# A change to a kernel

A Trainium2 kernel in raw Bass. Each change is traced through the code before it is run; then its result is given, and at the end why.

## The inputs

From the reference program:

~~~python
kernel_name = 'mk_seq_preln_d1_jaxref_r8_3629d3'
~~~

The reference program's inputs, by name, type and shape:

~~~text
L0_attn_x: float32 [8, 512, 128]
L0_attn_norm_w: float32 [128]
L0_attn_W_in: float32 [512, 128]
L0_attn_conv_w: float32 [256, 1, 4]
L0_attn_conv_b: float32 [256]
L0_attn_W_dt: float32 [256, 256]
L0_attn_b_dt: float32 [256]
L0_attn_W_B: float32 [16, 256]
L0_attn_W_C: float32 [16, 256]
L0_attn_A_log: float32 [256, 16]
L0_attn_D_param: float32 [256]
L0_attn_W_out: float32 [128, 256]
L0_attn_residual_scale: float32 []
L0_ffn_Wg: float32 [128, 16]
L0_ffn_w1: float32 [16, 128, 512]
L0_ffn_w2: float32 [16, 512, 128]
~~~

## The kernel

This version passes the check below. Parts that the changes do not touch are left out, as marked.

~~~python
from contextlib import ExitStack
import concourse.bass as bass
from concourse import mybir
ALU = mybir.AluOpType
ACT = mybir.ActivationFunctionType
AX_X = mybir.AxisListType.X
F32 = mybir.dt.float32
BF16 = mybir.dt.bfloat16
I32 = mybir.dt.int32
P = 128
SEG = 10
SLOT = SEG + 1
SPW = 6
HALF = 3
WIN = SPW * SEG
COLS = WIN + 1
TAPS = 4
GRID = WIN + TAPS
RING = 3
LNK = 6
EPS_LN, EPS_RMS = 1e-5, 1e-6
NO_TOKEN = 65536.0
MAX_NORM = 20.0
def at_least(eng, sem, n):
    if isinstance(n, int) and n <= 0:
        return
    eng.wait_ge(sem, n)
def mamba_moe(nc, x, norm_w, W_in, conv_w, conv_b, W_dt, b_dt, W_B, W_C, A_log, D_param, W_out,
              residual_scale, Wg, w1, w2, out):
    B, T, DM = x.shape
    DI, NST = A_log.shape
    E, _, F = w1.shape
    H = DI // P
    RH = NST * B
    ROWS = H * RH
    NSEG = (T + SEG - 1) // SEG
    NWIN = (NSEG + SPW - 1) // SPW
    TILES = B * GRID // P
    TOK = B * T
    NT = TOK // P
    CAP = (TOK + E - 1) // E
    FC = F // P
    CT = CAP // P
    assert DM == P and TILES * P == 512 and CAP == 256 and NWIN == 9 and B * SEG * H == 160
    BS = B * SEG
    GRAN = [(0, 82), (82, 128), (128, 210), (210, ROWS)]
    NG = len(GRAN)
    SQROW = 208
    SQC = H * NST + 1
    CP0 = 8
    CGRP = [(0, 6), (6, CP0)]
    NP = NST - CP0
    WHOLE = [0, 1, 2, 3, 4, 5, 6, 7, 15, 16, 17, 18, 19, 20, 30, 31]
    HALVES = [k for k in range(H * NST) if k not in WHOLE]
    PARTS = 3
    BROW = 2 * 32 + 1
    with ExitStack() as ctx:
        def sb(name, shape, dt=F32):
            return ctx.enter_context(nc.sbuf_tensor(name, shape, dt))
        def sem(name):
            return ctx.enter_context(nc.semaphore(name))
        def dram(name, shape):
            return nc.dram_tensor(name, shape, F32, kind="Internal").ap()
# ... lines 64 to 71 left out
        ident = sb("ident", [P, P])
        sel = sb("sel", [P, B, B])
        ones_w = sb("ones_w", [P, P])
        ones_b = sb("ones_b", [PARTS * CP0, P], BF16)
        wT = sb("wT", [P, 18, P])
# ... lines 77 to 134 left out
        ps = ctx.enter_context(nc.psum_tensor("ps", [P, 8, 512], F32))
        CBANK = (3, 4)
        YB, PA, PB = 5, 6, 7
        FCOL = H * BS
        NCOL = FCOL + B
        LCOL = NCOL + SQC
        def cols(t, hf):
            return t[:, hf, :].rearrange("p (b c) -> p b c", b=B)
        def rows(t, r):
            return t[:, r, :].rearrange("p (r c) -> p r c", c=SLOT)
        def bank(k):
            return ps[:, k, :]
        def bankc(k):
            return ps[:, k, 0:B * COLS]
        def upper_half(t):
            return t.bitcast(BF16).rearrange("p (c two) -> p c two", two=2)[:, :, 1]
        def region(G):
            if G % 2:
                return ps[:, 2, :]
            return ps[:, 0:2, :].rearrange("p k c -> p (k c)")
# ... lines 155 to 191 left out
        N_SMALL = 5
        LAST_SEGS = NSEG - SPW * (NWIN - 1)
        LS = NSEG - 1
        LAST_STEPS = T - SEG * LS
        assert LAST_STEPS == 2
        last_done = sem("last_done"); cp_last = sem("cp_last")
        def steps(S):
            return LAST_STEPS if S == LS else SEG
        def residual(o):
            return (xx, xnb) if o == NWIN - 1 else (xxr, h2b)
        def turned(o):
            return xnT_h2 if o == NWIN - 1 else h2T
        def logits(o):
            return lg_last if o == NWIN - 1 else lgb
        def lg_place(o):
            if o < NWIN - 2:
                return YB, LCOL
            return (PB, CBANK[0])[o - NWIN + 2], 0
        def place_of(S):
            return S // SPW, S % SPW
# ... lines 212 to 216 left out
        NS = E * CT
        def take(area, start, *shape):
            n = 1
            for d in shape:
                n *= d
            flat = area[:, start:start + n]
            names = "abcd"[:len(shape)]
            pat = " ".join(names)
            sizes = {c: d for c, d in zip(names, shape)}
            return (flat if len(shape) == 1 else flat.rearrange(f"p ({pat}) -> p {pat}", **sizes)), start + n
        WR = 4
        LOK = 8
# ... lines 229 to 247 left out
        AHEAD = 7
        xTs, o = take(z, o, 2, CAP)
        hTs, _ = take(hf_, 0, 2, FC, CAP)
# ... lines 251 to 255 left out
        def half(o, n):
            t, o = take(dAf, o, n // 2)
            return t.bitcast(BF16), o
# ... lines 259 to 285 left out
        PRE, SLOTS, GATES = 0, 6, 7
# ... lines 287 to 300 left out
        def sp_tail(sp):
            sp.wait_ge(exp_done, NG * NSEG)
            def load_w1(e, k):
                sp.dma_start(w1s[:, k, :], w1[bass.ds(e, 1)].rearrange("o m f -> (o m) f")).then_inc(ld_w1[k], 16)
            def load_w2(e, k):
                sp.dma_start(w2s[:, k], w2[bass.ds(e, 1)].rearrange("o (c p) m -> (o p) c m", p=P)).then_inc(ld_w2[k], 16)
# ... lines 307 to 320 left out
            def gather(e):
                at_least(pool, xin_ready, e - WR + 1)
                at_least(pool, xxe_ready, e - WR + 1)
                for t in range(CT):
                    i = CT * e + t
                    pool.indirect_dma_start(xs[:, e % WR, t, :], None, rows_d,
                                            bass.IndirectOffsetOnAxis(ap=gidx[:, i:i + 1], axis=0),
                                            bounds_check=TOK - 1, oob_is_err=False).then_inc(gathered[e % WR], 16)
            def scatter(e):
                for t in range(CT):
                    i = CT * e + t
                    pool.indirect_dma_start(outr, bass.IndirectOffsetOnAxis(ap=sidx[:, i:i + 1], axis=0),
                                            fin[:, e % WR, t, :], None,
                                            bounds_check=TOK - 1, oob_is_err=False).then_inc(scattered[e % WR], 16)
# ... lines 335 to 351 left out
            def turn_in(e, q):
                act.wait_ge(xeT_done, e + 1)
                at_least(act, up_done, 2 * (e - 1))
                act.copy(xTs[:, q, :], ps[:, q, 0:CAP]).then_inc(xeT_ready, 1)
            def relu(e, q):
                act.wait_ge(up_done, 2 * e + 1)
                at_least(act, down_done, e - 1)
                act.activation(hTs[:, q, 0:2].rearrange("p c s -> p (c s)"), ps[:, 2 + 2 * q, :],
                               ACT.Relu).then_inc(relu_a, 1)
            def keep_xx(e, k):
                at_least(act, fin_made, e - WR + 1)
                act.copy(xxe[:, k], xs[:, k, :, DM:2 * DM]).then_inc(xxe_ready, 1)
            def take_in(e, k, loads):
                act.wait_ge(gathered[k], 16 * CT * loads)
                at_least(act, xeT_done, e - 1)
                act.copy(xin[:, k % 2], xs[:, k, :, 0:DM]).then_inc(xin_ready, 1)
# ... lines 368 to 389 left out
        def route_step(dve, n):
            def step(ins):
                n[0] += 1
                ins.then_inc(rt, 1)
                dve.wait_ge(rt, n[0])
            return step
# ... lines 396 to 452 left out
            def relu(e, q):
                dve.wait_ge(up_done, 2 * e + 2)
                at_least(dve, down_done, e - 1)
                dve.tensor_scalar(hTs[:, q, 2:4].rearrange("p c s -> p (c s)"), ps[:, 3 + 2 * q, :], 0.0, None,
                                  ALU.max).then_inc(relu_b, 1)
            def take_out(e, k, before):
                dve.wait_ge(down_done, e + 1)
                dve.wait_ge(xxe_ready, e + 1)
                at_least(dve, scattered[k], 16 * CT * before)
                for t in range(CT):
                    ins = dve.scalar_tensor_tensor(out=fin[:, k, t, :], in0=ps[:, 6 + k % 2, t * P:(t + 1) * P],
                                                   scalar=gs[:, bass.ds(CT * e + t, 1)], in1=xxe[:, k, t, :],
                                                   op0=ALU.mult, op1=ALU.add)
                ins.then_inc(fin_made, 1)
# ... lines 467 to 488 left out
        def pe_tail(pe):
            pe.wait_ge(tot_ready, 1)
            pe.matmul(ps[:, PRE, 0:E], tri[:], tot, start=True, stop=True).then_inc(pre_mm, 1)
            pe.wait_ge(hi_ready, 2)
            pe.wait_ge(places_in, 1)
# ... lines 494 to 499 left out
            def gates():
                pe.wait_ge(gtw_done, 3)
                for k in range(NT):
                    ins = pe.matmul(ps[:, GATES, 0:3 * NS], ohlo[:, k // LOK, :, k % LOK], gtw[:, :, :, k].rearrange("p f c -> p (f c)"),
                                    start=(k == 0), stop=(k == NT - 1))
                ins.then_inc(gates_done, 1)
            def turn(e, k):
                pe.wait_ge(xin_ready, e + 1)
                at_least(pe, xeT_ready, e - 1)
                for t in range(CT):
                    ins = pe.transpose(ps[:, k, t * P:(t + 1) * P], xin[:, k, t, :], ident[:])
                ins.then_inc(xeT_done, 1)
# ... lines 512 to 524 left out
            def down(e, k, loads):
                q = k
                pe.wait_ge(ld_w2[k], 16 * loads)
                pe.wait_ge(relu_a, e + 1)
                pe.wait_ge(relu_b, e + 1)
                at_least(pe, fin_made, e - 1)
                for t in range(CT):
                    for c in range(FC):
                        ins = pe.matmul(ps[:, 6 + q, t * P:(t + 1) * P], hTs[:, q, c, t * P:(t + 1) * P],
                                        w2s[:, k, c, :], start=(c == 0), stop=(c == FC - 1))
                ins.then_inc(down_done, 1)
# ... lines 536 to 562 left out
        def _(sp):
# ... lines 564 to 568 left out
            sp.dma_start(rs[:], residual_scale.unsqueeze(0).to_broadcast([P, 1])).then_inc(ld_small, 16)
            sp.dma_start(bdt[:], b_dt.rearrange("(k p) -> p k", p=P), allow_slow_non_contiguous=True).then_inc(ld_small, 16)
            sp.dma_start(dpar[:], D_param.rearrange("(k p) -> p k", p=P), allow_slow_non_contiguous=True).then_inc(ld_small, 16)
            sp.dma_start(z[:, 10 * P:14 * P].rearrange("p (j c) -> p j c", j=H),
                         W_dt.rearrange("(j p) c -> p j c", p=P)).then_inc(ld_wd, 16)
# ... lines 574 to 581 left out
            for q in range(2):
                sp.dma_start(cdg_d[q].rearrange("s k n c -> (s k n c)").rearrange("(p c) -> p c", p=12 * B),
                             cdg[0:12 * B].rearrange("p q c -> p (q c)")[:, 0:SPW * PARTS * CP0 * CP0 * BS // (12 * B)]).then_inc(st_cz, 16)
            def store_xx(v):
                sp.wait_ge(xx_made, v + 1)
                sp.dma_start(xx_d[v], xx[:].rearrange("p i m -> p (i m)")).then_inc(st_xx, 16)
            def store_b(v):
                sp.wait_ge(bsb_ready, v + 1)
                sp.dma_start(b_d[v].rearrange("s n c -> n s c"),
                             bsb[32:32 + NST].rearrange("p s b t -> p s (b t)")).then_inc(st_b, 16)
            def store_c(v):
                sp.wait_ge(cs_ready, v + 1)
                sp.dma_start(c_d[v].rearrange("s n c -> n s c"),
                             cs[CP0:NST, 0].rearrange("p (s c) -> p s c", c=BS)).then_inc(st_c, 16)
                at_least(sp, cb_done, 2 * SPW * (v - 1))
                if v == 0:
                    sp.wait_ge(st_cz, 32)
                sp.wait_ge(cs_split, 2 * (v + 1))
                for part in range(PARTS):
                    d = cdg_d[v % 2]
                    d = bass.AP(tensor=d.tensor, offset=d.offset + part * CP0 * CP0 * BS,
                                ap=[[(CP0 + 1) * BS, CP0], [PARTS * CP0 * CP0 * BS, SPW], [1, BS]])
                    sp.dma_start(d, cs[0:CP0, part].rearrange("p (s c) -> p s c", c=BS)).then_inc(st_cd, 16)
            def spread_b(S):
                w, s = place_of(S)
                at_least(sp, bm_done, H * (S - RING + 1))
                sp.wait_ge(st_b, 16 * (w + 1))
                sp.dma_start(bb[:, S % RING, :], b_d[w, s].rearrange("(o n) c -> o (n c)", o=1)
                             .to_broadcast([P, NST * BS])).then_inc(ld_bb[S % RING], 16)
            def load_cd(S):
                w, s = place_of(S)
                at_least(sp, cb_done, 2 * (S - 1))
                sp.wait_ge(st_cd, 16 * PARTS * (w + 1))
                sp.dma_start(cdg[0:PARTS * CP0, S % 2, :],
                             cdg_d[w % 2, s].rearrange("k n c -> k (n c)")).then_inc(ld_cd[S % 2], 16)
            def spread_cp(S):
                w, s = place_of(S)
                at_least(sp, cp_done, S - RING + 1)
                sp.wait_ge(st_c, 16 * (w + 1))
                sp.dma_start(cc4[:, S % RING, :], c_d[w, s].rearrange("(o n) c -> o (n c)", o=1)
                             .to_broadcast([P, NP * BS])).then_inc(ld_cc[S % RING], 16)
            def load_x(v):
                sp.wait_ge(xx_made, 1 if v == 2 else v)
                sp.wait_ge(xn_ready, 1 if v == 2 else v)
                t0 = WIN * v - 3
                n = min(GRID, T - t0)
                for q in range(2):
                    sp.dma_start(xt[q * GRID:q * GRID + n, :, :], xq[q, t0:t0 + n]).then_inc(ld_x, 16)
            def load_xx(o):
                at_least(sp, st_x1, 96 * o)
                sp.wait_ge(st_xx, 16 * (o + 1))
                sp.dma_start(xxr[:].rearrange("p i m -> p (i m)"), xx_d[o]).then_inc(ld_xx, 16)
            def store_out(o, n):
                if o < NWIN - 1:
                    sp.wait_ge(h2_ready, o + 1)
                else:
                    sp.wait_ge(h2_last, 1)
                res, nrm2 = residual(o)
                for buf, dst, width, c0 in ((nrm2, rows_d, 2 * DM, 0), (res, rows_d, 2 * DM, DM), (res, outr, DM, 0)):
                    for q in range(2):
                        d = dst[bass.ds(WIN * o + q * T, (TILES - 1) * 2 * T + n), c0:c0 + DM]
                        d = bass.AP(tensor=d.tensor, offset=d.offset,
                                    ap=[[width, n], [2 * T * width, TILES], [1, DM]])
                        sp.dma_start(d, buf[q * GRID + 3:q * GRID + 3 + n, :, :]).then_inc(st_x1, 16)
            def store_lg(o, n):
                sp.wait_ge(lg_ready, o + 1)
                for q in range(2):
                    d = lg_d[bass.ds(WIN * o + q * T, (TILES - 1) * 2 * T + n), :]
                    d = bass.AP(tensor=d.tensor, offset=d.offset,
                                ap=[[E, n], [2 * T * E, TILES], [1, E]])
                    sp.dma_start(d, logits(o)[q * GRID + 3:q * GRID + 3 + n, :, :]).then_inc(st_lg, 16)
# ... lines 653 to 695 left out
        def _(pool):
            pool.memset(ident[:], 0.0).then_inc(const_pool, 1)
            pool.wait_ge(const_pool, 1)
            pool.affine_select(out=ident[:], in_=ident[:], compare_op=ALU.not_equal, fill=1.0, base=0,
# ... lines 700 to 707 left out
                def step(ins):
                    n[0] += 1
                    ins.then_inc(ln_small, 1)
                    pool.wait_ge(ln_small, LNK * (v - 1) + n[0])
# ... lines 712 to 735 left out
            def make_u(v, hf):
                pool.wait_ge(dt_step, 2 * (v + 1))
                pool.wait_ge(xc_ready, 2 * v + hf + 1)
                at_least(pool, bm_done, H * SPW * (v - 1))
                pool.tensor_tensor(u[:, v % 2, hf, :], dtb[:, v % 2, hf, :], xc[:, v % 3, hf, :],
                                   ALU.mult).then_inc(u_done, 1)
# ... lines 742 to 755 left out
            def c_last(S):
                pool.wait_ge(ld_cc[S % RING], 16 * (S // RING + 1))
                pool.wait_ge(gscan, NG * (S + 1))
                if S == LS:
                    pool.wait_ge(last_done, 1)
                n = steps(S)
                m = rows(h, S % RING).rearrange("p (f r) t -> p f r t", f=H)[:, :, CP0 * B:NST * B, 0:n]
                pool.tensor_tensor(m, m, cc4[:, S % RING, :].rearrange("p (r t) -> p r t", t=SEG)[:, :, 0:n]
                                   .unsqueeze(1).to_broadcast([P, H, NP * B, n]),
                                   ALU.mult).then_inc(cp_last if S == LS else cp_done, 1)
            def split_c(v):
                pool.wait_ge(cs_ready, v + 1)
                at_least(pool, st_cd, 16 * PARTS * v)
                for part in range(1, PARTS):
                    src = cs[:, part - 1]
                    pool.tensor_tensor(cs[:, part], src, upper_half(src), ALU.subtract).then_inc(cs_split, 1)
                    pool.wait_ge(cs_split, 2 * v + part)
            def root(k):
                pool.wait_ge(s8_ready, k + 1)
                pool.tensor_tensor(fac8[:], s8[:], neghalf_e[0:B, 0:1], ALU.pow).then_inc(rec_done, 1)
            def out_pool(o):
                pool.wait_ge(st2_done, o + 1)
                pool.tensor_tensor(ve2[:], mv2[:, :, 1], eps_ln, ALU.add).then_inc(rstd2_done, 1)
                pool.tensor_tensor(nmean2[:], mv2[:, :, 0], minus4[:], ALU.mult).then_inc(rstd2_done, 1)
                pool.wait_ge(rstd2_done, 4 * o + 1)
                pool.tensor_tensor(rstd2[:], ve2[:], neghalf_e[:], ALU.pow).then_inc(rstd2_done, 1)
                pool.wait_ge(rstd2_done, 4 * o + 3)
                pool.tensor_tensor(nbias2[:], nmean2[:], rstd2[:], ALU.mult).then_inc(rstd2_done, 1)
            def root_last():
                pool.wait_ge(st2_done, NWIN)
                pool.wait_ge(xx_made, NWIN)
                pool.tensor_tensor(ve2[:], mv[:, :, 1], eps_ln, ALU.add).then_inc(last_root, 1)
                pool.wait_ge(last_root, 1)
                pool.tensor_tensor(rstd_last, ve2[:], neghalf_e[:], ALU.pow).then_inc(last_root, 1)
# ... lines 790 to 842 left out
        def _(act):
# ... lines 844 to 862 left out
            def evac_xT(v):
                act.wait_ge(xT_done, v + 1)
                at_least(act, g_done, 2 * v)
                act.copy(xnT[:].rearrange("p b t -> p (b t)"), bank(PA)).then_inc(xnT_ready, 1)
            def decay(G):
                S, g = G // NG, G % NG
                w, s = place_of(S)
                r0, r1 = GRAN[g]
                if s % HALF == 0:
                    act.wait_ge(tanh_done, max(tanh_at[w, k, s // HALF] for k in range(r0 // B, (r1 - 1) // B + 1)))
                at_least(act, gscan, G - 1)
                n = LAST_STEPS - 1 if S == LS else SEG
                act.activation(region(G)[:, 0:(r1 - r0) * SLOT].rearrange("p (r c) -> p r c", c=SLOT)[:, :, 1:1 + n],
                               zall[:, r0:r1, SEG * s:SEG * s + n], ACT.Exp, scale=16.0).then_inc(exp_done, 1)
            def square_last(S, part):
                act.wait_ge(gscan, NG * S + 3 + part)
                if part == 0:
                    act.wait_ge(nrm_done, S + 1)
                r0, r1 = ((0, SQROW), (SQROW, ROWS))[part]
                act.activation(sq_r[:, r0 // B:r1 // B, :],
                               rows(h, S % RING)[:, r0:r1, SEG].rearrange("p (r b) -> p r b", b=B),
                               ACT.Square).then_inc(sq_done, 1)
            def norm_x(v):
                act.wait_ge(ln_small, LNK * v)
                at_least(act, xT_done, v)
                for i in range(TILES):
                    ins = act.activation(xnb[:, i, :], xt[:, i, :], ACT.Identity, scale=lnp[:, 1, i:i + 1],
                                         bias=lnp[:, 3, i:i + 1])
                ins.then_inc(xn_ready, 1)
            def add_norm(v):
                at_least(act, st_xx, 16 * v)
                for i in range(TILES):
                    ins = act.activation(xx[:, i, :], xt[:, i, :], ACT.Identity, scale=lnp[:, 4, i:i + 1],
                                         bias=lnp[:, 2, i:i + 1])
                ins.then_inc(xx_made, 1)
            def silu_x(v, hf):
                at_least(act, xc_ready, 2 * (v - 1) + hf + 1)
                act.wait_ge(xh_done, 2 * v + hf + 1)
                act.activation(thx[:, hf, :], bankc((PA, PB)[hf]), ACT.Tanh).then_inc(th_done, 1)
            def tanh_gate(v, hf):
                act.wait_ge(g_done, hf + 1 if v == 0 else 2 * (v + 1))
                if hf == 0:
                    at_least(act, yg_done, SPW * (v - 1))
                act.activation(sgn[:, v % 2, hf, :], bankc((PA, PB)[hf]), ACT.Tanh).then_inc(tg_done, 1)
            def half_tanh_dt(v, hf):
                at_least(act, u_done, H * (v - 1))
                act.wait_ge(dt_done, 2 * v + hf + 1)
                act.activation(dtb[:, v % 2, hf, :], bankc((PA, PB)[hf]), ACT.Tanh, scale=0.5,
                               bias=bdt[:, hf:hf + 1]).then_inc(dt_read, 1)
# ... lines 912 to 924 left out
            def log_dt(v):
                act.wait_ge(dt_read, 2 * (v + 1))
                act.activation(dtb[:, v % 2], dtb[:, v % 2], ACT.Ln, scale=-0.5, bias=sgb[:, 0:1]).then_inc(ln_step, 1)
            def clamp_dt(v):
                act.wait_ge(ln_step, v + 1)
                act.activation(dtb[:, v % 2], dtb[:, v % 2], ACT.Tanh, scale=-0.5 / 0.0495,
                               bias=spb[:, 0:1]).then_inc(dt_step, 1)
            def scale_dt(v):
                act.wait_ge(dt_step, 2 * v + 1)
                act.activation(dtb[:, v % 2], dtb[:, v % 2], ACT.Copy, scale=0.0495 / 0.5, bias=0.0505).then_inc(dt_step, 1)
            def make_h2(o):
                act.wait_ge(rstd2_done, 4 * (o + 1))
                res, nrm2 = residual(o)
                at_least(act, st_x1, 96 * o)
                at_least(act, h2T_done, o)
                for i in range(TILES):
                    ins = act.activation(nrm2[:, i, :], res[:, i, :], ACT.Identity, scale=rstd2[:, i:i + 1],
                                         bias=nbias2[:, i:i + 1])
                ins.then_inc(h2_ready, 1)
            def evac_h2T(o):
                act.wait_ge(h2T_done, o + 1)
                if o < NWIN - 1:
                    at_least(act, lg_done, o)
                act.copy(turned(o)[:].rearrange("p i m -> p (i m)"), bank(PB if o < NWIN - 1 else CBANK[1])).then_inc(h2T_ready, 1)
            tanh_at = {}
            def part_of(k):
                return next(g for g, (r0, r1) in enumerate(GRAN) if (k + 1) * B <= r1)
# ... lines 952 to 969 left out
            def first_half(v, k0, k1):
                for k in HALVES[k0:k1]:
                    row_tanh(v, k, 0, HALF * SEG)
            def second_half(v, k0, k1):
                for k in (list(range(NST)) if v == 0 else HALVES)[k0:k1]:
                    row_tanh(v, k, HALF * SEG, WIN)
            def whole(v, k0, k1):
                for k in WHOLE[k0:k1]:
                    row_tanh(v, k, 0, WIN)
            def opening_rows(k0, k1, t1):
                for k in range(k0, k1):
                    row_tanh(0, k, 0, t1)
# ... lines 982 to 986 left out
            act.activation(wT[:, 8:10, :].rearrange("p k c -> p (k c)"), ps[:, 2, 0:2 * P], ACT.Identity, scale=nwh[:, 0:1])
            act.copy(wT[:, 10:12, :].rearrange("p k c -> p (k c)"), ps[:, 2, 2 * P:4 * P])
            evac_xT(0)
            act.wait_ge(wtr_done, 4)
            act.copy(wT[:, 12:16, :].rearrange("p k c -> p (k c)"), bank(3)).then_inc(w_rest, 1)
            act.wait_ge(wtr_done, 5)
            act.copy(wT[:, 16:18, :].rearrange("p k c -> p (k c)"), ps[:, 4, 0:2 * P]).then_inc(w_out, 1)
            for hf in range(H):
                silu_x(0, hf)
# ... lines 996 to 1002 left out
            act.wait_ge(da_zero, 1)
            opening_rows(0, 11, HALF * SEG)
            decay(0)
            opening_rows(11, 16, HALF * SEG)
            decay(1)
            for S in range(NSEG):
                w, s = place_of(S)
                v1, v2, o = w + 1, w + 2, w - 1
# ... lines 1011 to 1036 left out
                elif s == 5:
                    whole(v1, 5, 7)
                if S + 1 < NSEG:
                    square_last(S, 0)
                if S == 0:
# ... lines 1042 to 1050 left out
                elif s == 5:
                    whole(v1, 7, 8)
                if S + 1 < NSEG:
                    square_last(S, 1)
                if S == 0:
# ... lines 1056 to 1060 left out
                if s == (3 if w == NWIN - 1 else 4) and out_:
                    evac_h2T(o)
                if S + 1 < NSEG:
                    decay(NG * S + 4)
                    decay(NG * S + 5)
# ... lines 1066 to 1088 left out
        def _(dve):
# ... lines 1090 to 1103 left out
            dve.memset(sgb[:], 0.5 + 2.0 ** -24)
            dve.memset(ones_w[:], 1.0)
            dve.memset(ones_b[:], 1.0)
            dve.wait_ge(const_dve, 4)
# ... lines 1108 to 1110 left out
            def ln_stats(v, src, b6, m2, ready, count, step, done):
                dve.wait_ge(ready, count)
                for i in range(TILES):
                    ins = dve.bn_stats(b6[:, i, :], src[:, i, :])
                ins.then_inc(step, 1)
                dve.wait_ge(step, v + 1)
                dve.memset(pad[:], 0.0)
                for i in range(TILES):
                    ins = dve.bn_aggr(m2[:, i, :], b6[:, i, :])
                ins.then_inc(done, 1)
            def ln_in(v):
                src, ready, count = ((xt, ld_x0, 64), (xxr, ld_x1, 32), (xt, ld_x, 32 * (v - 1)))[min(v, 2)]
                ln_stats(v, src, bst, mv, ready, count, stat_step, ln_stat)
            def norm_x(v):
                src = (xt, xxr)[v]
                if v == 0:
                    dve.wait_ge(ln_first, 4)
                else:
                    dve.wait_ge(ln_small, LNK * v)
                at_least(dve, xT_done, v)
                for i in range(TILES):
                    ins = dve.tensor_scalar(xnb[:, i, :], src[:, i, :], lnp[:, 1, i:i + 1], lnp[:, 3, i:i + 1],
                                            ALU.mult, ALU.add)
                ins.then_inc(xn_ready, 1)
            def add_norm(v):
                src = (xt, xxr)[v]
                if v == 0:
                    dve.wait_ge(ln_first, 8)
                at_least(dve, st_xx, 16 * v)
                for i in range(TILES):
                    ins = dve.tensor_scalar(xx[:, i, :], src[:, i, :], lnp[:, 4, i:i + 1], lnp[:, 2, i:i + 1],
                                            ALU.mult, ALU.add)
                ins.then_inc(xx_made, 1)
            def evac_bc():
                dve.wait_ge(bc_done, 1)
                grp = lambda t: t.rearrange("p (b c) -> p b c", b=B)
                bk = CBANK[0]
                dve.tensor_copy(b0s[32:32 + NST, :], grp(ps[32:32 + NST, bk, 0:B * COLS])[:, :, 0]).then_inc(b0_ready, 1)
                dve.tensor_copy(bsb[32:32 + NST].rearrange("p s b t -> p b s t"),
                                grp(ps[32:32 + NST, bk, 0:B * COLS])[:, :, 1:COLS]
                                .rearrange("p b (s t) -> p b s t", t=SEG)).then_inc(bsb_ready, 1)
                dve.tensor_copy(cs[:, 0].rearrange("p (s b t) -> p b s t", s=SPW, b=B),
                                grp(ps[0:NST, bk, 0:B * COLS])[:, :, 0:WIN]
                                .rearrange("p b (s t) -> p b s t", t=SEG)).then_inc(cs_ready, 1)
            def scale_dt():
                dve.wait_ge(dt_step, 1)
                dve.tensor_scalar(dtb[:, 0], dtb[:, 0], 0.0495 / 0.5, 0.0505, ALU.mult, ALU.add).then_inc(dt_step, 1)
            def make_xc(v, hf):
                dve.wait_ge(th_done, 2 * v + hf + 1)
                at_least(dve, y_done, SPW * (v - 2))
                at_least(dve, u_done, H * (v - 2))
                dve.scalar_tensor_tensor(out=xc[:, v % 3, hf, :], in0=thx[:, hf, :], scalar=1.0,
                                         in1=bankc((PA, PB)[hf]), op0=ALU.add, op1=ALU.mult).then_inc(xc_ready, 1)
            def make_gate(v, hf):
                dve.wait_ge(tg_done, 2 * v + hf + 1)
                dve.scalar_tensor_tensor(out=sgn[:, v % 2, hf, :], in0=sgn[:, v % 2, hf, :], scalar=1.0,
                                         in1=bankc((PA, PB)[hf]), op0=ALU.add, op1=ALU.mult).then_inc(sg_made, 1)
            def take_norm(k):
                dve.wait_ge(nrm_done, k + 1)
                dve.tensor_reduce(s8[:], ps[0:B, YB, NCOL:NCOL + SQC], AX_X, ALU.add).then_inc(s8_ready, 1)
            def restart(k, last):
                dve.wait_ge(fac_done, k + 1)
                at_least(dve, y_done, k - RING + 1)
                dve.scalar_tensor_tensor(
                    out=rows(h, k % RING)[:, :, 0].rearrange("p (r b) -> p r b", b=B),
                    in0=ps[:, YB, FCOL:FCOL + B].unsqueeze(1).to_broadcast([P, H * NST, B]), scalar=1.0,
                    in1=last.rearrange("p (r b) -> p r b", b=B), op0=ALU.min, op1=ALU.mult).then_inc(h0_ready, 1)
            def gate_y(S):
                w, s = place_of(S)
                dve.wait_ge(y_done, S + 1)
                dve.wait_ge(sg_made, 2 * (w + 1))
                if s == 0:
                    at_least(dve, op_done, w - 1)
                dve.tensor_tensor(
                    yg[:, w % 2].rearrange("p h b t -> p (h b) t")[:, :, 3 + SEG * s:3 + SEG * (s + 1)],
                    ps[:, YB, 0:H * BS].rearrange("p (r t) -> p r t", t=SEG),
                    sgn[:, w % 2].rearrange("p h (b c) -> p (h b) c", c=COLS)[:, :, SEG * s:SEG * (s + 1)],
                    ALU.mult).then_inc(yg_done, 1)
            def scan(S, g):
                G = NG * S + g
                dve.wait_ge(exp_done, G + 1)
                dve.wait_ge(bm_done, H * S + (1, 1, 2, 2)[g])
                if g == 0:
                    dve.wait_ge(h0_ready, S + 1)
                r0, r1 = GRAN[g]
                hs = h[:, S % RING, r0 * SLOT:r1 * SLOT]
                dve.tensor_tensor_scan(hs, region(G)[:, 0:(r1 - r0) * SLOT], hs, 0.0, ALU.mult, ALU.add).then_inc(gscan, 1)
            def last_step():
# ... lines 1199 to 1201 left out
                for g in range(NG):
                    G = NG * LS + g
                    r0, r1 = GRAN[g]
                    dve.wait_ge(exp_done, G + 1)
                    dve.tensor_tensor(sqb[:, r0:r1], hr[:, r0:r1, 0],
                                      region(G)[:, 0:(r1 - r0) * SLOT].rearrange("p (r c) -> p r c", c=SLOT)[:, :, 1],
                                      ALU.mult).then_inc(gscan, 1)
                dve.wait_ge(gscan, NG * NSEG)
                dve.wait_ge(bm_done, H * NSEG)
                dve.tensor_tensor(hr[:, :, 1], hr[:, :, 1], sqb[:, 0:ROWS], ALU.add).then_inc(last_done, 1)
            def last_y():
# ... lines 1213 to 1217 left out
                sl = sgn[:, w % 2].rearrange("p f (b c) -> p f b c", c=COLS)[:, :, :, SEG * s:SEG * s + n]
                dve.wait_ge(cm_done, 4 * NSEG)
                dve.wait_ge(cp_last, 1)
                dve.wait_ge(sg_made, 2 * NWIN)
                for hf in range(H):
                    ins = dve.tensor_reduce(yl[:, hf], hr[:, hf, :, 0:n, :], AX_X, ALU.add)
# ... lines 1224 to 1233 left out
            def c_mult(S, j, n0, n1):
                dve.wait_ge(cb_done, 2 * S + j + 1)
                if S == LS:
                    dve.wait_ge(last_done, 1)
                else:
                    dve.wait_ge(gscan, NG * (S + 1))
                bk, c0, n = CBANK[j], (n0 - CGRP[j][0]) * BS, steps(S)
                m = rows(h, S % RING).rearrange("p (f r) t -> p f r t", f=H)[:, :, n0 * B:n1 * B, 0:n]
                dve.tensor_tensor(m, m, ps[:, bk, c0:c0 + (n1 - n0) * BS].rearrange("p (r t) -> p r t", t=SEG)[:, :, 0:n]
                                  .unsqueeze(1).to_broadcast([P, H, (n1 - n0) * B, n]),
                                  ALU.mult).then_inc(cm_done, 2 if (n0, n1) == CGRP[j] else 1)
            def add_out(o):
                dve.wait_ge(op_done, o + 1)
                res = residual(o)[0]
                if res is xxr:
                    dve.wait_ge(ld_xx, 16 * (o + 1))
                else:
                    dve.wait_ge(xx_made, NWIN)
                dve.scalar_tensor_tensor(out=res[:].rearrange("p i m -> p (i m)"), in0=bank(PA if res is xxr else CBANK[0]), scalar=rs[:, 0:1],
                                         in1=res[:].rearrange("p i m -> p (i m)"), op0=ALU.mult,
                                         op1=ALU.add).then_inc(x1_done, 1)
            def out_stats(o):
                ln_stats(o, residual(o)[0], bst2, mv2 if o < NWIN - 1 else mv, x1_done, o + 1, stat2_step, st2_done)
            def norm_last():
                dve.wait_ge(last_root, 2)
                dve.wait_ge(xT_done, NWIN)
                for i in range(TILES):
                    ins = dve.tensor_scalar(xnb[:, i, :], xx[:, i, :], mv[:, i, 0:1], rstd_last[:, i:i + 1],
                                            ALU.subtract, ALU.mult)
                ins.then_inc(h2_last, 1)
            def evac_lg(o):
                dve.wait_ge(lg_done, o + 1)
                if o < NWIN - 1:
                    at_least(dve, st_lg, 32 * o)
                bk, c0 = lg_place(o)
                dve.tensor_copy(logits(o)[:].rearrange("p i e -> p (i e)"), ps[:, bk, c0:c0 + TILES * E]).then_inc(lg_ready, 1)
            dve.wait_ge(const_dve, 2)
            ln_in(0)
# ... lines 1272 to 1279 left out
            dve.wait_ge(wtr_done, 1)
            dve.tensor_scalar(wT[:, 0:4, :].rearrange("p k c -> p (k c)"), bank(0), nwh[:, 0:1], None,
                              ALU.mult).then_inc(w_x0, 1)
            add_norm(0)
# ... lines 1284 to 1287 left out
            for hf in range(H):
                dve.tensor_scalar(diag_d[:, hf, :], ident[:], dpar[:, hf:hf + 1], None, ALU.mult).then_inc(rs_s, 1)
            dve.wait_ge(w_x1, 1)
            dve.wait_ge(w_rest, 1)
# ... lines 1292 to 1321 left out
            restart(0, h_first)
            for S in range(NSEG):
                w, s = place_of(S)
                v1, v2, o = w + 1, w + 2, w - 1
                prep, out_ = v1 < NWIN, o >= 0
                last = S + 1 == NSEG
                if last:
                    last_step()
                    c_mult(S, 0, 0, 6)
                    c_mult(S, 1, 6, CP0)
                    last_y()
                    gate_y(S - 1)
# ... lines 1334 to 1337 left out
                scan(S, 1)
                if S == 0:
                    ln_in(2)
                scan(S, 2)
                if s == 0 and w > 0 and prep:
                    make_xc(v1, 1)
                if s == 3 and prep:
                    make_gate(v1, 0)
                scan(S, 3)
                if S > 0:
                    gate_y(S - 1)
                if s == 5 and out_:
                    evac_lg(o)
                c_mult(S, 0, 0, 4)
                take_norm(S + 1)
                c_mult(S, 0, 4, 6)
                n0 = 6
                if S == 0:
                    make_xc(1, 0)
                elif s == 2 and out_ and w < NWIN - 1:
                    add_out(o)
                elif s == 3 and prep:
                    make_gate(v1, 1)
                elif s == 4 and w + 3 < NWIN:
                    ln_in(w + 3)
                elif s == 5 and v2 < NWIN:
                    make_xc(v2, 0)
                c_mult(S, 1, n0, CP0)
                restart(S + 1, rows(h, S % RING)[:, :, SEG])
                if S == 0:
                    make_xc(1, 1)
            for o in range(NWIN - 2, NWIN):
                add_out(o)
                out_stats(o)
            norm_last()
            steps_of_routing = [0]
            route_consts(dve, steps_of_routing)
            evac_lg(NWIN - 2)
            evac_lg(NWIN - 1)
            dve_tail(dve, steps_of_routing)
        @block.tensor
        def _(pe):
            pe.wait_ge(const_pool, 2)
            def turn_w(k, src):
                return pe.transpose(ps[:, k // 4, (k % 4) * P:(k % 4 + 1) * P], src, ident[:])
            def turn_weights():
                pe.wait_ge(taps_a, 1)
                for k in range(4):
                    ins = turn_w(k, nat[:, k, :])
                ins.then_inc(wtr_done, 1)
                pe.wait_ge(taps_v, 1)
                for k in range(4, 8):
                    ins = turn_w(k, nat[:, k, :])
                ins.then_inc(wtr_done, 1)
                pe.wait_ge(ld_tap, 32)
                for k in range(2):
                    turn_w(8 + k, win_n[:, 2 + k, :])
                pe.wait_ge(ld_wd, 16)
                for k in range(10, 12):
                    ins = turn_w(k, nat[:, k, :])
                ins.then_inc(wtr_done, 1)
                pe.wait_ge(ld_bc, 32)
                for k in range(12, 16):
                    ins = turn_w(k, nat[:, k, :])
                ins.then_inc(wtr_done, 1)
            def turn_x(v):
                pe.wait_ge(xn_ready, v + 1)
                bk = PA
                if v == 1:
                    bk = 1
                    pe.wait_ge(w_x1, 1)
                elif v > 1:
                    pe.wait_ge(sg_made, 2 * (v - 1) + 1)
                for i in range(TILES):
                    ins = pe.transpose(ps[:, bk, i * P:(i + 1) * P], xnb[:, i, :], ident[:])
                ins.then_inc(xT_done, 1)
            def project_x(v, hf, k0=0, k1=TAPS):
                if k0 == 0:
                    if hf == 0:
                        pe.wait_ge(xnT_ready, v + 1)
                        if v == 1:
                            pe.wait_ge(sg_made, 1)
                    else:
                        at_least(pe, sg_made, 2 * v)
                        at_least(pe, h2T_ready, v - 2)
                if k0 == 0:
                    if v == 0:
                        pe.wait_ge(cb_split, 4)
                    pe.matmul(bankc((PA, PB)[hf]), upper_half(cbr[:, hf * P:(hf + 1) * P]), half_b[:],
                              start=True, stop=False)
                for k in range(k0, k1):
                    ins = pe.matmul(bankc((PA, PB)[hf]), wT[:, hf * TAPS + k, :], xnT[:, :, k:k + COLS],
                                    start=False, stop=(k == TAPS - 1))
                if k1 == TAPS:
                    ins.then_inc(xh_done, 1)
            def project_gate(v, hf):
                if hf == 0:
                    at_least(pe, x1_done, v - 1)
                    pe.wait_ge(dt_read, 2 * v + 1)
                elif v == 0:
                    pe.wait_ge(dt_read, 2)
                else:
                    pe.wait_ge(cs_ready, v + 1)
                    pe.wait_ge(bsb_ready, v + 1)
                pe.matmul(bankc((PA, PB)[hf]), wT[:, 8 + hf, :], xnT[:, :, 3:GRID],
                          start=True, stop=True).then_inc(g_done, 1)
            def project_dt(v, hf, ih):
                pe.wait_ge(xc_ready, 2 * v + max(ih, hf) + 1)
                ins = pe.matmul(bankc((PA, PB)[hf]), wT[:, 10 + hf * H + ih, :], xc[:, v % 3, ih, :],
                                start=(ih == 0), stop=(ih == H - 1))
                if ih == H - 1:
                    ins.then_inc(dt_done, 1)
            def project_bc(v, ih):
                if v == 0:
                    pe.wait_ge(xc_ready, ih + 1)
                else:
                    pe.wait_ge(dt_read, 2 * (v + 1))
                ins = pe.matmul(bankc(CBANK[0] if v == 0 else PB), wT[:, 14 + ih, :], xc[:, v % 3, ih, :], start=(ih == 0), stop=(ih == H - 1))
                if ih == H - 1:
                    ins.then_inc(bc_done, 1)
            def project_out(o, i0=0, i1=TILES):
                bk = PA
                if o == NWIN - 1:
                    pe.wait_ge(yg_done, NSEG)
                    bk = CBANK[0]
                elif i0 == 0:
                    pe.wait_ge(yg_done, SPW * (o + 1))
                    if o + 2 < NWIN:
                        pe.wait_ge(dt_read, 2 * (o + 2) + 1)
                    else:
                        pe.wait_ge(sg_made, 2 * (o + 1) + 1)
                for i in range(i0, i1):
                    for hf in range(H):
                        ins = pe.matmul(ps[:, bk, i * P:(i + 1) * P],
                                        yg[:, o % 2, hf].rearrange("p b t -> p (b t)")[:, i * P:(i + 1) * P],
                                        wT[:, 16 + hf, :], start=(hf == 0), stop=(hf == H - 1))
                if i1 == TILES:
                    ins.then_inc(op_done, 1)
            def turn_h2(o):
# ... lines 1477 to 1481 left out
                if o + 2 < NWIN:
                    pe.wait_ge(sg_made, 2 * (o + 3))
                elif o + 2 == NWIN:
                    pe.wait_ge(sg_made, 2 * NWIN)
                    pe.wait_ge(lg_ready, o)
                else:
                    bk = CBANK[1]
                for i in range(TILES):
                    ins = pe.transpose(ps[:, bk, i * P:(i + 1) * P], residual(o)[1][:, i, :], ident[:])
                ins.then_inc(h2T_done, 1)
            def route(o, S):
                pe.wait_ge(h2T_ready, o + 1)
                bk, c0 = lg_place(o)
                if o < NWIN - 2:
                    pe.wait_ge(h0_ready, S + 1)
                    pe.wait_ge(yg_done, S - 1)
                for i in range(TILES):
                    ins = pe.matmul(ps[:, bk, c0 + i * E:c0 + (i + 1) * E], turned(o)[:, i, :], wg_s[:], start=True, stop=True)
                ins.then_inc(lg_done, 1)
            def norm_sum(k):
                pe.wait_ge(sq_done, 2 * k + 1)
                at_least(pe, yg_done, k - 1)
                w, s = place_of(k - 1)
                if s == 5:
                    at_least(pe, lg_ready, w)
                for b in range(B):
                    ins = pe.matmul(ps[0:B, YB, NCOL:NCOL + SQC], sel[:, b, :], sq_b[:, b, :],
                                    start=(b == 0), stop=(b == B - 1))
                ins.then_inc(nrm_done, 1)
            def norm_spread(k):
                pe.wait_ge(rec_done, k + 1)
                pe.matmul(ps[:, YB, FCOL:FCOL + B], fac8[:, 0:1].to_broadcast([B, P]), ident[0:B, 0:B],
                          start=True, stop=True).then_inc(fac_done, 1)
            def spread_c(S, j):
                if j == 0:
                    pe.wait_ge(ld_cd[S % 2], 16 * (S // 2 + 1))
                at_least(pe, cm_done, 4 * S + (-2, 0)[j])
                n0, n1 = CGRP[j]
                pe.matmul(ps[:, CBANK[j], 0:(n1 - n0) * BS], ones_b[:],
                          upper_half(cdg[0:PARTS * CP0, S % 2, n0 * BS:n1 * BS]),
                          start=True, stop=True).then_inc(cb_done, 1)
            def keep_clock(bk=PA, S=0):
                if S > 0:
                    pe.wait_ge(cm_done, 4 * S)
                pe.matmul(bank(bk), ones_w[:], wT[:, 0:4, :].rearrange("p k c -> p (k c)"), start=True, stop=True)
            def sum_states(S, n0, n1):
                hr = rows(h, S % RING).rearrange("p (f r) t -> p f r t", f=H)
                for n in range(n0, n1):
                    pe.matmul(ps[:, YB, 0:H * BS], ident[:], hr[:, :, n * B:(n + 1) * B, 0:SEG],
                              start=(n == 0), stop=False)
            def sum_y(S):
                w, s = place_of(S)
                pe.wait_ge(cm_done, 4 * S + 4)
                pe.wait_ge(h0_ready, S + 2)
                at_least(pe, yg_done, S)
                sum_states(S, 0, CP0)
                pe.wait_ge(cp_done, S + 1)
                sum_states(S, CP0, NST)
                for hf in range(H):
                    ins = pe.matmul(ps[:, YB, hf * BS:(hf + 1) * BS], diag_d[:, hf, :],
                                    xc[:, w % 3, hf, :].rearrange("p (b c) -> p b c", c=COLS)[:, :, SEG * s:SEG * (s + 1)],
                                    start=False, stop=(hf == H - 1))
                ins.then_inc(y_done, 1)
            turn_weights()
            turn_x(0)
            pe.wait_ge(ld_wo, 32)
            for k in range(16, 18):
                ins = turn_w(k, nat[:, k, :])
            ins.then_inc(wtr_done, 1)
            pe.wait_ge(w_x0, 1)
            project_x(0, 0)
            pe.wait_ge(w_x1, 1)
            project_x(0, 1)
            pe.wait_ge(w_rest, 1)
            project_dt(0, 0, 0)
            project_bc(0, 0)
            project_dt(0, 1, 0)
            project_dt(0, 0, 1)
            project_dt(0, 1, 1)
            project_bc(0, 1)
            for hf in range(H):
                project_gate(0, hf)
            turn_x(1)
            norm_sum(0)
            norm_spread(0)
            project_x(1, 0)
            project_x(1, 1)
            pe.wait_ge(const_dve, 6)
            pe.wait_ge(w_out, 1)
            for done in (cs_ready, bsb_ready, b0_ready):
                pe.wait_ge(done, 1)
            pe.wait_ge(rs_s, 4)
            for S in range(NSEG):
                w, s = place_of(S)
                v1, v2, o = w + 1, w + 2, w - 1
                prep, ln, out_ = v1 < NWIN, v2 < NWIN, o >= 0
                last = S + 1 == NSEG
                if last:
                    spread_c(S, 0)
                    spread_c(S, 1)
                    sum_y(S - 1)
                    project_out(NWIN - 1)
                    for _ in range(3):
                        keep_clock(0)
                    turn_h2(o)
                    turn_h2(NWIN - 1)
                    route(o, S)
                    continue
                if s == 5 and out_:
                    route(o, S)
                if S > 0:
                    sum_y(S - 1)
                spread_c(S, 0)
                if s == 1 or w == NWIN - 1:
                    spread_c(S, 1)
                if S == 0:
                    for _ in range(4):
                        keep_clock(CBANK[1])
                if s == 0 and w > 0 and prep:
                    project_dt(v1, 0, 0)
                    project_dt(v1, 1, 0)
                if s == 2 and out_:
                    project_out(o, 0, TILES if w < NWIN - 1 else 2)
                if s == 3 and ln:
                    keep_clock(CBANK[1], S)
                    turn_x(v2)
                if s == 4 and out_:
                    turn_h2(o)
                if S == 2:
                    for _ in range(2):
                        keep_clock(CBANK[1])
                norm_sum(S + 1)
                if s != 1 and w < NWIN - 1:
                    spread_c(S, 1)
                if s == 2 and prep:
                    project_gate(v1, 1)
                if s == 1 and prep:
                    project_bc(v1, 0)
                if s == 3 and ln:
                    project_x(v2, 0, 0, 1)
                if s == 4 and ln:
                    project_x(v2, 0, 3, 4)
                if s == 5 and ln:
                    project_x(v2, 1, 2, 3)
                if S + 2 == NSEG:
                    project_out(o, 2, TILES)
                norm_spread(S + 1)
                if S == 0:
                    project_dt(v1, 0, 0)
                    project_dt(v1, 1, 0)
                if s == 0 and prep:
                    project_dt(v1, 0, 1)
                    project_dt(v1, 1, 1)
                if s == 1 and prep:
                    project_bc(v1, 1)
                if s == 2 and prep:
                    project_gate(v1, 0)
                if s == 3 and ln:
                    project_x(v2, 0, 1, 3)
                if s == 4 and ln:
                    project_x(v2, 1, 0, 2)
                if s == 5 and ln:
                    project_x(v2, 1, 3, 4)
            route(NWIN - 1, NSEG)
            pe_tail(pe)
_INS = ['L0_attn_x', 'L0_attn_norm_w', 'L0_attn_W_in', 'L0_attn_conv_w', 'L0_attn_conv_b', 'L0_attn_W_dt',
        'L0_attn_b_dt', 'L0_attn_W_B', 'L0_attn_W_C', 'L0_attn_A_log', 'L0_attn_D_param', 'L0_attn_W_out',
        'L0_attn_residual_scale', 'L0_ffn_Wg', 'L0_ffn_w1', 'L0_ffn_w2']
def kernel(**inputs):
    import numpy as _np
    import concourse.bacc as _bacc
    from concourse import mybir as _mybir
    from concourse.bass_utils import run_bass_kernel_spmd as _run
    nc = _bacc.Bacc("TRN2", target_bir_lowering=False, num_devices=1)
    arrays, args = {}, []
    for name in _INS:
        a = _np.ascontiguousarray(inputs[name])
        if a.ndim == 0:
            a = a.reshape(1)
        arrays[f"in_{name}_dram"] = a
        args.append(nc.dram_tensor(f"in_{name}_dram", a.shape, _mybir.dt.from_np(a.dtype), kind="ExternalInput").ap())
    shape = inputs['L0_attn_x'].shape
    args.append(nc.dram_tensor("out_0_dram", shape, _mybir.dt.float32, kind="ExternalOutput").ap())
    mamba_moe(nc, *args)
    r = _run(nc, [arrays], core_ids=[0])
    return r.results[0]["out_0_dram"]
~~~

## The check

Each version is built for the chip and then run in the instruction-level simulator with its race detector on. The run must end, and the outputs must be finite and agree with the reference within bounds. A version can fail by a data race, a semaphore race, a deadlock, NaN or inf, wrong values, a read of memory that it has not written, or a refusal by the build. The simulator fills memory that was never written with NaN and refuses most reads of bytes that still belong to an earlier tile.

## Change 1, to the kernel above

~~~diff
--- before.py
+++ after.py
@@ -1380,11 +1380,20 @@
             pe.wait_ge(const_pool, 2)
             def turn_w(k, src):
                 return pe.transpose(ps[:, k // 4, (k % 4) * P:(k % 4 + 1) * P], src, ident[:])
+            def idle_turns(n):
+                for _ in range(n):
+                    pe.matmul(ps[:, YB, 0:P], ident[:], ident[:], start=True, stop=True)
+            def idle_products(n):
+                for _ in range(n):
+                    pe.matmul(ps[:, PA, 0:2 * P], ones_w[:], wT[:, 0:2, :].rearrange("p k c -> p (k c)"),
+                              start=True, stop=True)
             def turn_weights():
+                idle_turns(14)
                 pe.wait_ge(taps_a, 1)
                 for k in range(4):
                     ins = turn_w(k, nat[:, k, :])
                 ins.then_inc(wtr_done, 1)
+                idle_turns(3)
                 pe.wait_ge(taps_v, 1)
                 for k in range(4, 8):
                     ins = turn_w(k, nat[:, k, :])
@@ -1543,6 +1552,7 @@
                                     start=False, stop=(hf == H - 1))
                 ins.then_inc(y_done, 1)
             turn_weights()
+            idle_turns(3)
             turn_x(0)
             pe.wait_ge(ld_wo, 32)
             for k in range(16, 18):
@@ -1610,9 +1620,17 @@
                 if S == 2:
                     for _ in range(2):
                         keep_clock(CBANK[1])
+                idling = SPW * (NWIN - 2) + HALF <= S < NSEG - 2
+                if idling:
+                    if w == NWIN - 2 and s == HALF:
+                        pe.wait_ge(sg_made, 2 * NWIN - 1)
+                        idle_products(2)
+                    idle_products(1)
                 norm_sum(S + 1)
                 if s != 1 and w < NWIN - 1:
                     spread_c(S, 1)
+                if idling:
+                    idle_products(1)
                 if s == 2 and prep:
                     project_gate(v1, 1)
                 if s == 1 and prep:
@@ -1626,6 +1644,8 @@
                 if S + 2 == NSEG:
                     project_out(o, 2, TILES)
                 norm_spread(S + 1)
+                if idling:
+                    idle_products(1)
                 if S == 0:
                     project_dt(v1, 0, 0)
                     project_dt(v1, 1, 0)
~~~

### Trace

1. Hunks in order.
 - `idle_turns(n)`: matmul into `ps[:, YB, 0:P]` (bank 5), `ident` as both operands, start and stop set, no semaphore.
 - `idle_products(n)`: matmul into `ps[:, PA, 0:2 * P]` (bank 6) from `ones_w` and `wT[:, 0:2, :]`, no semaphore.
 - `turn_weights`: 14 turns before the `taps_a` wait, 3 after the first `wtr_done` increment.
 - After `turn_weights()`: 3 more turns before `turn_x(0)`.
 - Main loop: `idling`; at one S a wait `sg_made >= 2 * NWIN - 1` and two products; then one product before `norm_sum(S + 1)`.
 - One product after the conditional `spread_c(S, 1)`.
 - One product after `norm_spread(S + 1)`.

2. Sizes. `TILES * P == 512` with `TILES = B * GRID // P` and GRID = 64 gives B = 8. `NWIN == 9` with SPW = 6 puts NSEG in 49..54. T fills whole tiles and `LAST_STEPS == 2`, so T = 10(NSEG − 1) + 2 lies in {482, 492, 502, 512, 522, 532}; TOK = 8T must divide into tiles of 128, which leaves T = 512, NSEG = 52, LS = 51. H = 2 follows from `B * SEG * H == 160`. `idling` is then 6·7 + 3 = 45 <= S < 50: S = 45, 46, 47 (w = 7, s = 3, 4, 5) and S = 48, 49 (w = 8, s = 0, 1).

3. Operands of `idle_turns`. Is `ident` complete? `pe.wait_ge(const_pool, 2)` precedes everything in the PE block. Pool does `memset(ident).then_inc(const_pool, 1)`, waits for 1, then issues the `affine_select` on `ident`; the end of that statement is left out. The following printed use by `turn_w` reads `ident` behind only this wait on Pool plus waits for its data, so value 2 is the select's. The operands are fp32 [128,128], the output 128 fp32 columns inside one bank: legal for TensorE.

4. Who else uses bank 5 at the start? `turn_w` uses `k // 4` for k = 0..17: banks 0 to 4. `turn_x(0)` uses PA = 6. The first printed PE write in YB is `norm_sum(0)`, after `turn_x(1)`. The DVE readers of YB, `take_norm` and `restart`, wait for `nrm_done` and `fac_done`, which PE increments after the idle turns in its own order. The Trainium skill's tensor engine page says matmuls start and complete in program order, so by `nrm_done` = 1 all 20 turns have landed. Startup code of DVE and ACT is partly left out; its visible evacuations touch banks 0, 2, 3, 4 and the projection banks.

5. Could the start flag of an idle turn disturb an accumulation? The PSUM page says a first matmul clears the written bits across the whole bank in its quadrants. The turns touch bank 5 alone, before any group there exists. The next group, `norm_sum(0)`, sets start at b = 0, and `sum_y` sets start at n = 0. The data left in columns 0..127 is overwritten by `sum_states` before `gate_y` reads it. Nothing remains of the idle result. The three turns inside `turn_weights` sit between transposes into banks 0 and 1, which do not accumulate.

6. `idle_products` operands. `ones_w` is written by DVE's memset and PE passes `const_dve >= 6` before the loop; `wT[:, 0:4]` comes with `w_x0`, waited before `project_x(0, 0)`. No later printed line rewrites either. `keep_clock` already reads both. Output width 256 fp32 is half a bank. Legal.

7. Bank PA at S = 45: what was there? At S = 44 (w = 7, s = 2, o = 6) PE runs `project_out(6)` into PA; `add_out(6)` on DVE reads it. Then `project_gate(8, 0)` waits `x1_done >= 7`, which is the increment of `add_out(6)`, and writes PA. Two readers follow: ACT's `tanh_gate(8, 0)` and DVE's `make_gate(8, 0)`. Is the first idle product after both? `make_gate(8, 0)` waits `tg_done >= 17`, reads PA, then increments `sg_made`.

8. The count of `sg_made`. Each v contributes two increments, hf = 0 then hf = 1; `last_y` waits `2 * NWIN` = 18 for all nine windows. In the loop `make_gate(v1, 0)` at s = 3 precedes `scan(S, 3)`, and `make_gate(v1, 1)` comes later in the same S. After v = 7 the count is 16, so 17 is `make_gate(8, 0)` itself. The new wait `2 * 9 - 1` = 17 closes both reads, the ACT one transitively. The wait comes before the first product, at S = 45, and PE order carries it to S = 46..49.

9. Can that wait deadlock? Before it at S = 45 PE has issued `sum_y(44)` and `spread_c(45, 0)`. Still unissued: `norm_sum(46)`, `spread_c(45, 1)`, `norm_spread(46)`. DVE reaches `make_gate(8, 0)` after scans of part 0 to 2 of S = 45, needing `h0_ready` 46, that is `restart(45)`, fed by `norm_spread(45)` from S = 44. ACT needs `g_done` 18: both `project_gate(8, 1)` and `(8, 0)` were issued at S = 44. `square_last(45, 0)` needs `nrm_done >= 46`, which is `norm_sum(45)`, also issued at S = 44. `norm_sum(46)` itself needs squares of S = 45, so nothing before the gate can require it. `c_mult(45, 1)` consumes `spread_c(45, 1)` only after the gate. No cycle.

10. PA for S = 45..49 and after. `ln` is false for w = 7 and 8 (v2 = 9, 10), so no `turn_x` or `project_x`. At S = 46 `turn_h2(6)` is partly left out, but `evac_h2T(6)` reads PB; its logits go to YB. At w = 8 `prep` is false, so no projections. `make_gate(8, 1)` reads PB. `project_out(7)` starts at S = 50 with `start=(hf == 0)`, after the last product at S = 49, on the same in-order engine. Its reader `add_out(7)` waits `op_done >= 8`. No accumulation group in PA is open while a product clears bits; split groups of `project_out(7)` lie wholly at S = 50.

11. Neighbours of the products: `norm_sum` and `norm_spread` in bank 5, `spread_c` in banks 3 and 4, none in bank 6. They add no increments, so no existing count moves. `idling` is evaluated after the `continue` of the last S, with plain integers.

12. Weighing. The riskiest access is the first product's overwrite of PA at S = 45, beside the gate's two readers; `pe.wait_ge(sg_made, 2 * NWIN - 1)` with `make_gate` waiting on `tg_done` closes it. The early turns use a bank with no visible user. The remaining doubt is unseen startup code in bank 5. The forecast is a pass.

Verdict before the run: it passes the check (chance of passing: 95 in 100).

### Result

The version passed the check. It also gave the right result on a Trainium2 chip.

## Why change 1 passed

A near version failed with a data race:

~~~text
PsumBankConflict: PSUM bank conflict (core 0): DVE READ(ps) and the earlier PE WRITE(ps) both use PSUM bank 4, partitions 0-31, and nothing orders them: the earlier instruction is PE instruction #1682 and engine DVE is only synchronized with PE instructions through #1681.
Prior Instruction I-9350 :  PE Matmult out=[dt.float32@ps_set+2208:[[4096, 128], [1, 256]]] in=[dt.float32@wT_set:[[2304, 128], [1, 256]], dt.float32@ones_w_set:[[128, 128], [1, 128]]] start_tensor_calc=True stop_tensor_calc=True tile_size=(128, 128) tile_position=(0, 0) 
[cut]
~~~

From that version to this one:

~~~diff
--- before.py
+++ after.py
@@ -1384,8 +1384,8 @@
                 for _ in range(n):
                     pe.matmul(ps[:, YB, 0:P], ident[:], ident[:], start=True, stop=True)
-            def idle_product():
-                c0 = (CP0 - CGRP[1][0]) * BS
-                pe.matmul(ps[:, CBANK[1], c0:c0 + 2 * P], ones_w[:], wT[:, 0:2, :].rearrange("p k c -> p (k c)"),
-                          start=True, stop=True)
+            def idle_products(n):
+                for _ in range(n):
+                    pe.matmul(ps[:, PA, 0:2 * P], ones_w[:], wT[:, 0:2, :].rearrange("p k c -> p (k c)"),
+                              start=True, stop=True)
             def turn_weights():
                 idle_turns(14)
@@ -1621,13 +1621,15 @@
                     for _ in range(2):
                         keep_clock(CBANK[1])
-                idling = w == NWIN - 1 or (w == NWIN - 2 and s >= HALF)
-                if idling and S + 2 < NSEG:
-                    for _ in range(4 if s == HALF else 1):
-                        idle_product()
+                idling = SPW * (NWIN - 2) + HALF <= S < NSEG - 2
+                if idling:
+                    if w == NWIN - 2 and s == HALF:
+                        pe.wait_ge(sg_made, 2 * NWIN - 1)
+                        idle_products(2)
+                    idle_products(1)
                 norm_sum(S + 1)
                 if s != 1 and w < NWIN - 1:
                     spread_c(S, 1)
-                if idling and S + 2 < NSEG:
-                    idle_product()
+                if idling:
+                    idle_products(1)
                 if s == 2 and prep:
                     project_gate(v1, 1)
@@ -1644,5 +1646,5 @@
                 norm_spread(S + 1)
                 if idling:
-                    idle_product()
+                    idle_products(1)
                 if S == 0:
                     project_dt(v1, 0, 0)
~~~

The easiest break is the first idle product at w = 7, s = 3 (S = 45). It overwrites bank PA, where `project_gate(8, 0)` left the gate that ACT's `tanh_gate(8, 0)` and DVE's `make_gate(8, 0)` still read. `pe.wait_ge(sg_made, 2 * NWIN - 1)` closes it: 17 is reached only by `make_gate(8, 0)`, which itself waits `tg_done` 17, so both readers are done. Until `project_out(7)` at S = 50, no printed line reads or writes PA except the products.

The near version put its product in `CBANK[1]`, bank 4, at column `c0 = (CP0 - CGRP[1][0]) * BS` = 2 · 80 = 160. The message's offset 2208 is 4 · 512 + 160, and its width is 256. The columns miss those of `spread_c(S, 1)`, 0 to 159, but the bank is the same. `c_mult(S, 1, ...)` on DVE reads bank 4, and its only wait on PE is for `cb_done`, set by `spread_c`; a product issued after it carries no increment, so DVE knows PE through #1681 and not #1682. The DVE reader is likely `c_mult`; the message does not name its line. The rule, collision by bank and quadrant whatever the columns, is in the message and in the Trainium skill's PSUM page.

The trace in hindsight. The forecast was right. Steps 7 and 8 decided it: the two readers of PA, and the count 16 + 1 = 17 that the new wait demands; step 10 carried it to S = 50. Recounted: B = 8, BS = 80, NSEG = 52, idling for S = 45 to 49, 14 + 3 + 3 = 20 turns. Two steps are loose, though their conclusions hold. Step 4 names only `take_norm` and `restart` as DVE readers of YB; `gate_y` and `evac_lg` read it too, behind `y_done` and `lg_done`, which PE also increments after the idle turns. In step 2 the tile assert alone would also admit B = 9; `B * SEG * H == 160` excludes it. Steps 3 and 4 rested partly on left-out lines, the end of the `affine_select` and the startup code; step 10 on the left-out start of `turn_h2`. The run settles these for the simulator; the chip's right result is reported separately.

To carry over. When filler matmuls without a semaphore are added, check every user of the whole PSUM bank, not just the columns written, and find what orders the last user before the first filler and the next user after the last.
